# A change to a kernel

A Trainium2 kernel in Tile for eight cores. Each change is traced through the code before it is run; then its result is given, and at the end why.

## The inputs

From the reference program:

~~~python
kernel_name = 'mk_vit_tower_postln_d1_tok_img1024_r4_bcb6dd'
~~~

The reference program's inputs, by name, type and shape, before any split over the cores:

~~~text
x: bfloat16 [16, 3, 96, 96]
L0_tok_W: bfloat16 [256, 768]
L0_tok_b: bfloat16 [256]
L0_tok_cls_token: bfloat16 [1, 1, 256]
L0_tok_pos_embedding: bfloat16 [1, 37, 256]
L0_attn_ln1_g: bfloat16 [256]
L0_attn_ln1_b: bfloat16 [256]
L0_attn_ln2_g: bfloat16 [256]
L0_attn_ln2_b: bfloat16 [256]
L0_attn_q_U: bfloat16 [256, 16, 48]
L0_attn_q_V: bfloat16 [16, 48, 16]
L0_attn_q_b: bfloat16 [16, 16]
L0_attn_k_U: bfloat16 [256, 16, 48]
L0_attn_k_V: bfloat16 [16, 48, 16]
L0_attn_k_b: bfloat16 [16, 16]
L0_attn_v_U: bfloat16 [256, 16, 48]
L0_attn_v_V: bfloat16 [16, 48, 16]
L0_attn_v_b: bfloat16 [16, 16]
L0_attn_out_U: bfloat16 [256, 192]
L0_attn_out_V: bfloat16 [192, 256]
L0_attn_out_b: bfloat16 [256]
L0_attn_fc1_U: bfloat16 [256, 128]
L0_attn_fc1_V: bfloat16 [128, 1024]
L0_attn_fc1_b: bfloat16 [1024]
L0_attn_fc2_U: bfloat16 [1024, 128]
L0_attn_fc2_V: bfloat16 [128, 256]
L0_attn_fc2_b: bfloat16 [256]
L0_ffn_gate_w: bfloat16 [15, 256]
L0_ffn_fc1_w: bfloat16 [15, 512, 256]
L0_ffn_fc1_b: bfloat16 [15, 512]
L0_ffn_geglu_mult: bfloat16 [15, 256]
L0_ffn_fc2_w: bfloat16 [15, 256, 256]
L0_ffn_fc2_b: bfloat16 [15, 256]
L0_ffn_s_fc1_w: bfloat16 [1024, 256]
L0_ffn_s_fc1_b: bfloat16 [1024]
L0_ffn_s_geglu_mult: bfloat16 [512]
L0_ffn_s_fc2_w: bfloat16 [256, 512]
L0_ffn_s_fc2_b: bfloat16 [256]
~~~

## The kernel

This version passes the check below.

~~~python
import concourse.bass as bass
import concourse.tile as tile
from concourse import mybir
BF = mybir.dt.bfloat16
F32 = mybir.dt.float32
AL = mybir.AluOpType
AF = mybir.ActivationFunctionType
AX = mybir.AxisListType
NT = 74
S = 37
E = 15
def input_shard_spec():
    return {"x": (("core_a", "core_b", "hbm"), None, None, None)}
def kernel(tc, ins, outs):
    nc = tc.nc
    pe, dve, act, pool, sp = nc.tensor, nc.vector, nc.scalar, nc.gpsimd, nc.sync
    out = outs[0]
    from contextlib import ExitStack
    with ExitStack() as ctx:
        cst = ctx.enter_context(tc.sbuf_pool(name="cst", bufs=1))
        wk = ctx.enter_context(tc.sbuf_pool(name="wk", bufs=1))
        psH = ctx.enter_context(tc.psum_pool(name="psH", bufs=1))
        psW = ctx.enter_context(tc.psum_pool(name="psW", bufs=1))
        psB = ctx.enter_context(tc.psum_pool(name="psB", bufs=6))
        def C(shape, dt=BF, name=None):
            return cst.tile(shape, dt, name=name)
        def bank(name, shape=(128, 512), dt=F32):
            return psB.tile(list(shape), dt, name=name, tag="b")
        def mm(o, l, r, start=False, stop=False):
            pe.matmul(o, lhsT=l, rhs=r, start=start, stop=stop, skip_group_check=True)
        def row(name, k):
            a = ins[name][:]
            return a.rearrange("(a k) -> a k", a=k)
        zz = C([128, 256], BF, "zz")
        X = C([128, 2, S, 16], BF, "X")
        Wn = C([128, 2, 1024], BF, "Wn")
        ident = C([128, 128], BF, "ident")
        identf = C([128, 128], F32, "identf")
        UT, Vc, Vbd, Wf = {}, {}, {}, {}
        for n in "qkv":
            UT[n] = C([128, 6, 256], BF, "UT" + n)
            Vc[n] = C([128, 6, 16], BF, "Vc" + n)
            Vbd[n] = C([128, 6, 8, 16], BF, "Vbd" + n)
            Wf[n] = C([128, 2, 256], BF, "Wf" + n)
        RA = C([39, 256], BF, "RA")
        M = C([128, 3, 8], BF, "M")
        VR1 = C([8, 128], BF, "VR1")
        VR3 = C([4, 128], BF, "VR3")
        VR2 = C([102, 128], BF, "VR2")
        mh = C([128, 1], F32, "mh")
        bm = C([128, 8], F32, "bm")
        mask = C([128, S], BF, "mask")
        P = C([128, 16, 64], BF, "P")
        Vt = C([128, 2, 8, 32], BF, "Vt")
        UTp = C([96, 2, 16, 32], BF, "UTp")
        WO = C([128, 4, 256], BF, "WO")
        cb = wk.tile([NT, 16], BF, name="cb")
        RV = C([1, 256], BF, "RV")
        RB = C([2, 256], BF, "RB")
        RC = C([16, 256], BF, "RC")
        gw = C([E, 256], BF, "gw")
        oU = C([128, 2, 192], BF, "oU")
        oV = C([96, 2, 256], BF, "oV")
        f1U = C([128, 2, 128], BF, "f1U")
        f1V = C([128, 1024], BF, "f1V")
        f2U = C([128, 8, 128], BF, "f2U")
        FB = C([128, 8], BF, "FB")
        f2V = C([128, 256], BF, "f2V")
        S1T = C([128, 2, 1024], BF, "S1T")
        S2T = C([128, 4, 256], BF, "S2T")
        GR = ((0, 3), (3, 7), (7, 11), (11, 15))
        W1T = [C([128, 2, 512 * (e1 - e0)], BF, "W1T%d" % e0) for e0, e1 in GR]
        W2T = [C([128, 2, 256 * (e1 - e0)], BF, "W2T%d" % e0) for e0, e1 in GR]
        ME = C([128, 3, 8, 16], BF, "ME")
        wa = wk.tile([128, 2], F32, name="wa")
        SEL = C([39, 2, S], BF, "SEL")
        HS = C([16, 4, 4, 32], BF, "HS")
        WT = C([128, 8, 256], BF, "WT")
        xT1 = wk.tile([128, 2, 112], BF, name="xT1")
        xT2 = wk.tile([128, 2, NT], BF, name="xT2")
        order = ctx.enter_context(ExitStack())
        order.enter_context(tc.manual_schedule(engines={pe.engine, dve.engine, act.engine, pool.engine}))
        dve.memset(zz[:], 0.0)
        dve.memset(X[:, :, 0, :], 0.0)
        dve.memset(X[32:64, :, 1:S, :], 0.0)
        dve.memset(Wn[:, :, 768:1024], 0.0)
        dve.memset(X[96:128, :, 1:S, :], 0.0)
        sp.dma_start(out=Wn[:, :, 0:768], in_=ins["L0_tok_W"][:, :].rearrange("(a p) k -> p a k", p=128))
        def load_u(n):
            sp.dma_start_transpose(out=UT[n][:], in_=ins["L0_attn_%s_U" % n].rearrange("d h r -> d (h r)"))
        for c in range(3):
            for b in range(2):
                src = ins["x"][b, c].rearrange("(hp i) w -> i hp w", i=16)
                dst = X[16 * c:16 * c + 16, b, 1:S, :].rearrange("p (h w) j -> p h (w j)", h=6)
                (sp if b == 0 else act).dma_start(out=dst, in_=src)
        load_u("q")
        load_u("k")
        load_u("v")
        sp.dma_start(out=oU[:], in_=ins["L0_attn_out_U"].rearrange("(a p) m -> p a m", p=128))
        sp.dma_start(out=oV[:], in_=ins["L0_attn_out_V"].rearrange("(a p) m -> p a m", p=96))
        sp.dma_start(out=RB[0:1, :], in_=row("L0_attn_out_b", 1))
        sp.dma_start(out=RB[1:2, :], in_=row("L0_attn_fc2_b", 1))
        sp.dma_start_transpose(out=S1T[:], in_=ins["L0_ffn_s_fc1_w"][:, :])
        sp.dma_start(out=VR3[0:2, :], in_=row("L0_attn_ln2_g", 2))
        sp.dma_start(out=VR3[2:4, :], in_=row("L0_attn_ln2_b", 2))
        sp.dma_start(out=f1U[:], in_=ins["L0_attn_fc1_U"].rearrange("(a p) m -> p a m", p=128))
        sp.dma_start_transpose(out=S2T[:], in_=ins["L0_ffn_s_fc2_w"][:, :])
        sp.dma_start(out=f1V[:], in_=ins["L0_attn_fc1_V"][:, :])
        sp.dma_start(out=FB[:], in_=ins["L0_attn_fc1_b"].rearrange("(p f) -> p f", f=8))
        between = [
            ((f2U[:], ins["L0_attn_fc2_U"].rearrange("(p f) m -> p f m", f=8)), (f2V[:], ins["L0_attn_fc2_V"][:, :])),
            ((VR2[0:30, :], ins["L0_ffn_geglu_mult"].rearrange("e (a k) -> (e a) k", k=128)), (VR2[30:34, :], row("L0_ffn_s_geglu_mult", 4))),
            ((VR2[34:94, :], ins["L0_ffn_fc1_b"].rearrange("e (a k) -> (e a) k", k=128)), (VR2[94:102, :], row("L0_ffn_s_fc1_b", 8))),
            ((gw[:], ins["L0_ffn_gate_w"][:, :]), (RC[0:15, :], ins["L0_ffn_fc2_b"][:, :])),
            ((RC[15:16, :], row("L0_ffn_s_fc2_b", 1)),),
        ]
        for g, (e0, e1) in enumerate(GR):
            for t, w, o in ((W1T, "fc1", "e f d -> (e f) d"), (W2T, "fc2", "e d f -> (e d) f")):
                sp.dma_start_transpose(out=t[g][:], in_=ins["L0_ffn_%s_w" % w][e0:e1].rearrange(o))
                if between:
                    for dst, src in between.pop(0):
                        sp.dma_start(out=dst, in_=src)
        def load_v(n):
            pool.dma_start(out=Vc[n][:], in_=ins["L0_attn_%s_V" % n].rearrange("h r e -> (h r) e").rearrange("(c p) e -> p c e", p=128))
        idle = psW.tile([NT, 256], F32, name="idle")
        def keep(n):
            for k in range(n):
                mm(idle[:], zz[:, 0:NT], zz[:], start=True, stop=True)
        Hb = psH.tile([NT, 256], F32, name="Hb", tag="H")
        H = Hb[:]
        act.activation(out=wa[:, 0:1], in_=zz[:, 0:1], func=AF.Exp)
        pool.memset(ident[:], 0.0)
        pool.affine_select(out=ident[:], in_=ident[:], compare_op=AL.not_equal, fill=1.0, base=0,
                           pattern=[[-1, 128]], channel_multiplier=1)
        pool.dma_start(out=RA[37:38, :], in_=ins["L0_tok_cls_token"][0])
        pool.dma_start(out=RA[38:39, :], in_=row("L0_tok_b", 1))
        pool.dma_start(out=RA[0:37, :], in_=ins["L0_tok_pos_embedding"][0])
        load_v("q")
        pool.memset(M[:], 1.0)
        pool.affine_select(out=M[:], in_=M[:], compare_op=AL.is_ge, fill=0.0, base=0,
                           pattern=[[128, 3], [-48, 8]], channel_multiplier=1)
        pool.affine_select(out=M[:], in_=M[:], compare_op=AL.is_ge, fill=0.0, base=47,
                           pattern=[[-128, 3], [48, 8]], channel_multiplier=-1)
        load_v("k")
        pool.dma_start(out=VR1[0:2, :], in_=row("L0_attn_ln1_g", 2))
        pool.dma_start(out=VR1[2:4, :], in_=row("L0_attn_ln1_b", 2))
        pool.dma_start(out=VR1[4:6, :], in_=ins["L0_attn_q_b"].rearrange("(c h) e -> c (h e)", c=2))
        pool.dma_start(out=VR1[6:8, :], in_=ins["L0_attn_k_b"].rearrange("(c h) e -> c (h e)", c=2))
        load_v("v")
        pool.dma_start(out=RV[:], in_=ins["L0_attn_v_b"].rearrange("(a h) e -> a (h e)", a=1))
        pool.memset(mh[:], -0.5)
        pool.memset(bm[:], 1.0)
        pool.affine_select(out=bm[:], in_=bm[:], compare_op=AL.is_ge, fill=0.0, base=0,
                           pattern=[[-16, 8]], channel_multiplier=1)
        pool.affine_select(out=bm[:], in_=bm[:], compare_op=AL.is_ge, fill=0.0, base=15,
                           pattern=[[16, 8]], channel_multiplier=-1)
        pool.memset(mask[:], 0.0)
        for b in range(2):
            pool.affine_select(out=mask[64 * b:64 * b + 64, :], in_=mask[64 * b:64 * b + 64, :],
                               compare_op=AL.is_ge, fill=-4.0e9, base=0,
                               pattern=[[-1, S]], channel_multiplier=1)
        dve.tensor_tensor(out=SEL[:, :, 1:S], in0=ident[0:39, 1:S].unsqueeze(1).to_broadcast([39, 2, S - 1]),
                          in1=ident[0:39, 38:39].unsqueeze(1).to_broadcast([39, 2, S - 1]), op=AL.add)
        dve.tensor_tensor(out=SEL[:, :, 0], in0=ident[0:39, 0:1].to_broadcast([39, 2]),
                          in1=ident[0:39, 37:38].to_broadcast([39, 2]), op=AL.add)
        act.copy(out=identf[:], in_=ident[:])
        dve.memset(P[:], 0.0)
        dve.memset(Vt[:], 0.0)
        dve.memset(xT1[:, :, NT:112], 0.0)
        dve.tensor_copy(out=HS[:].rearrange("p c g e -> p (c g) e"), in_=ident[0:16, 0:16].unsqueeze(2).to_broadcast([16, 16, 32]))
        dve.memset(UTp[:], 0.0)
        dve.tensor_copy(out=ME[:], in_=M[:].unsqueeze(3).to_broadcast([128, 3, 8, 16]))
        def expand(n, eng):
            for h2 in range(2):
                eng.tensor_tensor(out=Vbd[n][:, 3 * h2:3 * h2 + 3],
                                  in0=Vc[n][:, 3 * h2:3 * h2 + 3, :].unsqueeze(2).to_broadcast([128, 3, 8, 16]),
                                  in1=ME[:], op=AL.mult)
        def fold(n):
            t = bank("uv")
            for a in range(2):
                for hf in range(2):
                    for c in range(3):
                        mm(t[:, a * 256 + hf * 128:a * 256 + hf * 128 + 128], UT[n][:, 3 * hf + c, a * 128:(a + 1) * 128],
                           Vbd[n][:, 3 * hf + c].rearrange("p h e -> p (h e)"), start=(c == 0), stop=(c == 2))
            act.copy(out=Wf[n][:].rearrange("p a k -> p (a k)"), in_=t[:])
        keep(12)
        for a in range(2):
            t = bank("wt_ps", (128, 8, 128), BF)
            wv = Wn[:, a, :].rearrange("p (q u j) -> p u j q", u=2, j=8)
            for j in range(8):
                for u in range(2):
                    pe.transpose(t[64 * u:64 * u + 64, j, :], wv[:, u, j], ident[:])
            if a == 0:
                dve.tensor_copy(out=WT[:, :, 0:128], in_=t[:])
                dve.tensor_copy(out=X[64:112, :, 1:S, 0:8], in_=X[0:48, :, 1:S, 8:16])
                expand("q", dve)
            else:
                act.copy(out=WT[:, 0:4, 128:256], in_=t[:, 0:4])
                dve.tensor_copy(out=WT[:, 4:8, 128:256], in_=t[:, 4:8])
        expand("k", dve)
        mm(H, SEL[:].rearrange("p b n -> p (b n)"), RA[:], start=True)
        fold("q")
        Xv = X[:].rearrange("p b n j -> p j (b n)")
        for j in range(8):
            mm(H, Xv[:, j, :], WT[:, j, :], stop=(j == 7))
        last = [None]
        def stats(src, nm):
            st = wk.tile([NT, 6], F32, name="st" + nm)
            mv = wk.tile([NT, 2], F32, name="mv" + nm)
            r = wk.tile([NT, 1], F32, name="r" + nm)
            ve = wk.tile([NT, 1], F32, name="ve" + nm)
            dve.bn_stats(out=st[:], in_=src)
            dve.bn_aggr(out=mv[:], in_=st[:])
            dve.tensor_scalar(out=ve[:], in0=mv[:, 1:2], scalar1=1e-5, scalar2=None, op0=AL.add)
            last[0] = pool.tensor_tensor(out=r[:], in0=ve[:], in1=mh[0:NT], op=AL.pow)
            hc = wk.tile([NT, 256], F32, name="hc" + nm)
            dve.tensor_scalar(out=hc[:], in0=src, scalar1=mv[:, 0:1], scalar2=None, op0=AL.subtract)
            return hc, r
        def norm_T(src, nm, between=None):
            hc, r = stats(src, nm)
            if between:
                between()
            dg = wk.tile([NT, NT], F32, name="dg" + nm)
            dve.tensor_scalar(out=dg[:], in0=identf[0:NT, 0:NT], scalar1=r[:], scalar2=None, op0=AL.mult)
            ts = [bank("nT%d" % a) for a in range(2)]
            for a in range(2):
                mm(ts[a][:, 0:NT], hc[:, a * 128:(a + 1) * 128], dg[:], start=True, stop=True)
            return ts, hc, dg
        def affine(ts, vc, xT):
            dve.tensor_scalar(out=xT[:, 0, 0:NT], in0=ts[0][:, 0:NT], scalar1=vc[:, 0:1],
                              scalar2=vc[:, 2:3], op0=AL.mult, op1=AL.add)
            act.activation(out=xT[:, 1, 0:NT], in_=ts[1][:, 0:NT], func=AF.Identity,
                           scale=vc[:, 1:2], bias=vc[:, 3:4])
        vc = C([128, 8], F32, "vc")
        vc3 = C([128, 4], F32, "vc3")
        kbm = C([128, 2, 8], BF, "kbm")
        fold("k")
        def mid1():
            t = bank("vr_ps", (128, 1024), BF)
            pe.transpose(t[:, 0:8], VR1[:], ident[0:8, 0:8])
            act.copy(out=vc[:], in_=t[:, 0:8])
        ts, hc1, _ = norm_T(H, "1", mid1)
        expand("v", dve)
        affine(ts, vc, xT1)
        keep(2)
        qk = {}
        for nm, c in (("k", 1), ("k", 0), ("q", 0), ("q", 1)):
            if (nm, c) == ("q", 1):
                t = qk["q", 0]
            else:
                t = bank("qk", (128, 2, 128))
            qk[nm, c] = t
            c_ = c if nm == "q" else 0
            for a in range(2):
                mm(t[:, c_, 0:NT], Wf[nm][:, a, c * 128:(c + 1) * 128], xT1[:, a, 0:NT], start=(a == 0), stop=(a == 1))
        ut = bank("ut_ps", (128, 1024), BF)
        for m in range(2):
            for a in range(2):
                pe.transpose(ut[0:96, m * 256 + a * 128:m * 256 + a * 128 + 128], oU[:, a, m * 96:(m + 1) * 96], ident[:])
        K1 = wk.tile([128, NT], BF, name="K1")
        KT = wk.tile([128, 16, NT], BF, name="KT")
        QT = wk.tile([128, 2, NT], BF, name="QT")
        act.copy(out=K1[:], in_=qk["k", 1][:, 0, 0:NT])
        dve.tensor_tensor(out=kbm[:], in0=vc[:, 6:8].unsqueeze(2).to_broadcast([128, 2, 8]),
                          in1=bm[:].unsqueeze(1).to_broadcast([128, 2, 8]), op=AL.mult)
        dve.tensor_tensor(out=KT[:, 0:8, :], in0=qk["k", 0][:, 0, 0:NT].unsqueeze(1).to_broadcast([128, 8, NT]),
                          in1=bm[:].unsqueeze(2).to_broadcast([128, 8, NT]), op=AL.mult)
        for c in range(2):
            act.activation(out=QT[:, c, :], in_=qk["q", 0][:, c, 0:NT], func=AF.Identity, bias=vc[:, 4 + c:5 + c])
        act.copy(out=UTp[:, :, :, 0:16], in_=ut[0:96, 0:512].rearrange("p (m h e) -> p m h e", m=2, e=16))
        pool.tensor_tensor(out=KT[:, 8:16, :], in0=K1[:].unsqueeze(1).to_broadcast([128, 8, NT]),
                           in1=bm[:].unsqueeze(2).to_broadcast([128, 8, NT]), op=AL.mult)
        pool.memset(cb[:, E:16], 1.0)
        scs = []
        for hf in range(2):
            sc = bank("sc", (128, 8, 64))
            scs.append(sc)
            mm(sc[:, :, 0:S], ident[:], mask[:].unsqueeze(1).to_broadcast([128, 8, S]), start=True)
        for hf in range(2):
            for b in range(2):
                mm(scs[hf][64 * b:64 * b + S, :, 0:S], QT[:, hf, b * S:(b + 1) * S],
                   kbm[:, hf, :].unsqueeze(2).to_broadcast([128, 8, S]))
        for hf in range(2):
            for b in range(2):
                mm(scs[hf][64 * b:64 * b + S, :, 0:S], QT[:, hf, b * S:(b + 1) * S],
                   KT[:, 8 * hf:8 * hf + 8, b * S:(b + 1) * S], stop=True)
        def Pv(hs):
            return P[:, hs, 0:S].rearrange("p (i q) n -> p q i n", q=2)
        sub = wk.tile([128, 16, S], F32, name="sub")
        mx = wk.tile([128, 16], F32, name="mx")
        PTt = wk.tile([128, 2, 4, 128], BF, name="PTt")
        sm = wk.tile([128, 16], F32, name="sm")
        rs = wk.tile([128, 16], F32, name="rs")
        for hf in range(2):
            hs = slice(8 * hf, 8 * hf + 8)
            sc = scs[hf]
            dve.tensor_reduce(out=mx[:, hs], in_=sc[:, :, 0:S], axis=AX.X, op=AL.max)
            dve.tensor_tensor(out=sub[:, hs, :], in0=sc[:, :, 0:S],
                              in1=mx[:, hs].unsqueeze(2).to_broadcast([128, 8, S]), op=AL.subtract)
        def softmax(hf):
            hs = slice(8 * hf, 8 * hf + 8)
            act.activation(out=Pv(hs), in_=sub[:, hs, :].rearrange("p (q i) n -> p q i n", q=2), func=AF.Exp, scale=0.25)
            dve.tensor_reduce(out=sm[:, hs].rearrange("p (q i) -> p q i", q=2), in_=Pv(hs), axis=AX.X, op=AL.add)
        wos = [None, None]
        def out_w(c2):
            t = bank("wo_ps")
            wos[c2] = t
            for c in range(2):
                for m in range(2):
                    mm(t[:, c * 256:c * 256 + 256], UTp[:, m, 8 * c2 + 4 * c:8 * c2 + 4 * c + 4, :].rearrange("p h e -> p (h e)"),
                       oV[:, m, :], start=(m == 0), stop=(m == 1))
        def probs_T(hf):
            tp = bank("pt_ps", (128, 8, 128), BF)
            for i in range(4):
                pe.transpose(tp[:, i, :], P[:, 8 * hf + 2 * i:8 * hf + 2 * i + 2, :].rearrange("p h n -> p (h n)"), ident[:])
            return tp
        softmax(0)
        fold("v")
        softmax(1)
        dve.reciprocal(out=rs[:], in_=sm[:])
        out_w(0)
        vp = bank("vp", (128, 2, 256))
        for b in range(2):
            for p in range(2):
                vo = vp[64 * p:64 * p + 64, b, 0:128]
                mm(vo, ident[0:1, 0:1].to_broadcast([1, 64]), RV[:].rearrange("d (f q k) -> d q f k", f=2, q=2)[:, p], start=True)
                for a in range(2):
                    mm(vo, xT1[:, a, b * S:b * S + 64],
                       Wf["v"][:, a, :].rearrange("d (f q k) -> d q f k", f=2, q=2)[:, p], stop=(a == 1))
        act.copy(out=Vt[:, :, :, 0:16], in_=vp[:, :, 0:128].rearrange("p b (h e) -> p b h e", e=16))
        tps = [probs_T(0), probs_T(1)]
        out_w(1)
        act.copy(out=PTt[:, 0], in_=tps[0][:, 0:4, :])
        dve.tensor_copy(out=PTt[:, 1], in_=tps[1][:, 0:4, :])
        rp = bank("rp")
        pe.transpose(rp[0:16, 0:128], rs[:], identf[:])
        rb = wk.tile([16, 128], BF, name="rb")
        act.copy(out=rb[:], in_=rp[0:16, 0:128])
        act.copy(out=WO[:, 0:2, :].rearrange("p c k -> p (c k)"), in_=wos[0][:])
        ctxp = [bank("cx%d" % p) for p in range(2)]
        for hf in range(2):
            for i in range(4):
                for p in range(2):
                    for b in range(2):
                        mm(ctxp[p][32 * i:32 * i + 32, (hf * 2 + b) * S:(hf * 2 + b + 1) * S],
                           Vt[64 * p:64 * p + S, b, 4 * hf + i, :],
                           PTt[64 * p:64 * p + S, hf, i, b * 64:b * 64 + S], start=True, stop=True)
        keep(3)
        Rp = bank("Rp")
        for c in range(4):
            mm(Rp[:, c * NT:(c + 1) * NT].rearrange("p (b n) -> p b n", b=2), HS[:, c].rearrange("p g e -> p (g e)"),
               rb[:].rearrange("p (b n) -> p b n", b=2)[:, :, 0:S], start=True, stop=True)
        Rs = wk.tile([128, 4, NT], F32, name="Rs")
        act.copy(out=Rs[:].rearrange("p c n -> p (c n)"), in_=Rp[:, 0:4 * NT])
        act.copy(out=WO[:, 2:4, :].rearrange("p c k -> p (c k)"), in_=wos[1][:])
        act.activation(out=wa[:, 1:2], in_=Rs[:, 3, 0:1], func=AF.Gelu_apprx_tanh)
        cT = wk.tile([128, 4, NT], BF, name="cT")
        for p in range(2):
            dve.tensor_tensor(out=cT[:, p::2, :], in0=ctxp[p][:, 0:2 * NT].rearrange("p (c n) -> p c n", c=2),
                              in1=Rs[:, p::2, :], op=AL.mult)
        mm(H, ident[0:2, 0:1].to_broadcast([2, NT]), RB[:])
        fv = []
        for q in range(2):
            t = bank("f1v", (128, 4, 128))
            fv.append(t)
            mm(t[:, :, 0:NT], ident[:], FB[:, 4 * q:4 * q + 4].unsqueeze(2).to_broadcast([128, 4, NT]), start=True)
        keep(3)
        for c in range(4):
            mm(H, cT[:, c, :], WO[:, c, :], stop=(c == 3))
        keep(8)
        vc2 = C([128, 102], F32, "vc2")
        gT = C([128, 2, E], F32, "gT")
        def mid2():
            t = bank("vr3_ps", (128, 1024), BF)
            pe.transpose(t[:, 0:4], VR3[:], ident[0:4, 0:4])
            act.copy(out=vc3[:], in_=t[:, 0:4])
        ts, _, _ = norm_T(H, "2", mid2)
        affine(ts, vc3, xT2)
        keep(2)
        t = bank("f1")
        for a in range(2):
            mm(t[:, 0:NT], f1U[:, a, :], xT2[:, a, 0:NT], start=(a == 0), stop=(a == 1))
        m1 = wk.tile([128, NT], BF, name="m1")
        dve.tensor_copy(out=m1[:], in_=t[:, 0:NT])
        mm(H, ident[0:2, 1:2].to_broadcast([2, NT]), RB[:])
        hm = wk.tile([128, 8, NT], BF, name="hm")
        for q in range(2):
            for k in range(4):
                f = 4 * q + k
                mm(fv[q][:, k, 0:NT], f1V[:, f::8], m1[:], stop=True)
            act.activation(out=hm[:, 4 * q:4 * q + 4, :], in_=fv[q][:, :, 0:NT], func=AF.Gelu_apprx_tanh)
        act.activation(out=wa[:, 1:2], in_=hm[:, 7, 0:1], func=AF.Gelu)
        mm(H, identf[0:NT, 0:NT], hc1[:])
        t = bank("f2u")
        for f in range(8):
            mm(t[:, 0:NT], f2U[:, f, :], hm[:, f, :], start=(f == 0), stop=(f == 7))
        m2 = wk.tile([128, NT], BF, name="m2")
        dve.tensor_copy(out=m2[:], in_=t[:, 0:NT])
        keep(2)
        mm(H, m2[:], f2V[:], stop=True)
        keep(8)
        def mid3():
            t = bank("vr2_ps", (128, 1024), BF)
            pe.transpose(t[:, 0:102], VR2[:], ident[0:102, 0:102])
            act.copy(out=vc2[:], in_=t[:, 0:102])
            t = bank("gw_ps", (128, 8, 128), BF)
            for a in range(2):
                pe.transpose(t[:, a, 0:E], gw[:, a * 128:(a + 1) * 128], ident[0:E, 0:E])
            act.copy(out=gT[:], in_=t[:, 0:2, 0:E])
            keep(4)
        ts, hc3, dg3 = norm_T(H, "3", mid3)
        h1b = wk.tile([128, 2, NT], BF, name="h1b")
        h1f = wk.tile([128, 2, NT], F32, name="h1f")
        dve.tensor_copy(out=h1f[:, 0, :], in_=ts[0][:, 0:NT])
        dve.tensor_copy(out=h1b[:, 0, :], in_=ts[0][:, 0:NT])
        act.copy(out=h1f[:, 1, :], in_=ts[1][:, 0:NT])
        act.copy(out=h1b[:, 1, :], in_=ts[1][:, 0:NT])
        keep(2)
        Y = H
        aT = wk.tile([128, 34, NT], BF, name="aT")
        uT = wk.tile([128, 34, NT], BF, name="uT")
        def place(u):
            g = next(g for g, (e0, e1) in enumerate(GR) if u < e1)
            return g, u - GR[g][0]
        def fc1(u):
            t = bank("fc", (128, 4, 128))
            for k in (2, 3, 0, 1):
                if k == 0:
                    r0 = 34 + 4 * u if u < E else 94 + 2 * (u - E)
                    mm(t[:, 0:2, 0:NT], VR2[:], ident[0:102, r0:r0 + 2].unsqueeze(2).to_broadcast([102, 2, NT]), start=True)
                if u < E:
                    g, i = place(u)
                    w = lambda a: W1T[g][:, a, i * 512 + k * 128:i * 512 + k * 128 + 128]
                else:
                    f0 = (u - E) * 2 + (k % 2) + 4 * (k // 2)
                    w = lambda a: S1T[:, a, f0 * 128:f0 * 128 + 128]
                for a in range(2):
                    mm(t[:, k, 0:NT], w(a), h1b[:, a, :], start=(a == 0 and k >= 2), stop=(a == 1))
            return t
        def glu(u, t):
            gl = wk.tile([128, 2, NT], BF, name="gl", bufs=4)
            for k in range(2):
                bg = 34 + 4 * u + 2 + k if u < E else 98 + 2 * (u - E) + k
                act.activation(out=gl[:, k, :], in_=t[:, 2 + k, 0:NT], func=AF.Gelu, bias=vc2[:, bg:bg + 1])
            dst = uT if u < E else aT
            for k in range(2):
                dve.scalar_tensor_tensor(out=dst[:, 2 * u + k, :], in0=t[:, k, 0:NT], scalar=vc2[:, 2 * u + k:2 * u + k + 1],
                                         in1=gl[:, k, :], op0=AL.mult, op1=AL.mult)
        def comb(u, eng=pool):
            return eng.tensor_tensor(out=aT[:, 2 * u:2 * u + 2, :], in0=uT[:, 2 * u:2 * u + 2, :],
                               in1=cB[:, u:u + 1, :].to_broadcast([128, 2, NT]), op=AL.mult)
        def fc2(u):
            for k in range(2):
                if u < E:
                    g, i = place(u)
                    w = W2T[g][:, k, i * 256:i * 256 + 256]
                else:
                    w = S2T[:, 2 * (u - E) + k, :]
                mm(Y, aT[:, 2 * u + k, :], w, start=(u == E and k == 0), stop=True)
        lg = bank("lg")
        for a in range(2):
            mm(lg[0:NT, 0:E], h1f[:, a, :], gT[:, a, :], start=(a == 0), stop=(a == 1))
        tS0 = fc1(E)
        tS1 = fc1(E + 1)
        L = lg[0:NT, 0:E]
        t8 = wk.tile([NT, 8], F32, name="t8")
        dve.max(out=t8[:], in_=L)
        nm = wk.tile([NT, 1], F32, name="nm")
        dve.tensor_scalar(out=nm[:], in0=t8[:, 0:1], scalar1=-0.5, scalar2=None, op0=AL.mult)
        glu(E, tS0)
        th = wk.tile([NT, E], F32, name="th")
        act.activation(out=th[:], in_=L, func=AF.Tanh, scale=0.5, bias=nm[:])
        den = wk.tile([NT, E], F32, name="den")
        dve.tensor_scalar(out=den[:], in0=th[:], scalar1=-1.0, scalar2=1.0, op0=AL.mult, op1=AL.add)
        rd = wk.tile([NT, E], F32, name="rd")
        dve.reciprocal(out=rd[:], in_=den[:])
        ex = wk.tile([NT, E], F32, name="ex")
        se = wk.tile([NT, 1], F32, name="se")
        dve.scalar_tensor_tensor(out=ex[:], in0=th[:], scalar=1.0, in1=rd[:], op0=AL.add, op1=AL.mult, accum_out=se[:])
        glu(E + 1, tS1)
        em = wk.tile([NT, E], F32, name="em")
        s3 = wk.tile([NT, 1], F32, name="s3")
        dve.scalar_tensor_tensor(out=em[:], in0=L, scalar=t8[:, 2:3], in1=ex[:], op0=AL.is_ge, op1=AL.mult, accum_out=s3[:])
        sd = wk.tile([NT, 1], F32, name="sd")
        dve.scalar_tensor_tensor(out=sd[:], in0=se[:], scalar=1e-20, in1=s3[:], op0=AL.mult, op1=AL.add)
        rr = wk.tile([NT, 1], F32, name="rr")
        dve.reciprocal(out=rr[:], in_=sd[:])
        dve.tensor_scalar(out=cb[:, 0:E], in0=em[:], scalar1=rr[:], scalar2=None, op0=AL.mult)
        t0 = fc1(0)
        t1 = fc1(1)
        fc2(E)
        fc2(E + 1)
        t = bank("cb_ps", (128, 1024), BF)
        pe.transpose(t[0:16, 0:NT], cb[:], ident[0:NT, 0:NT])
        combT = wk.tile([16, NT], BF, name="combT")
        dve.tensor_copy(out=combT[:], in_=t[0:16, 0:NT])
        glu(0, t0)
        glu(1, t1)
        t2 = fc1(2)
        cB = wk.tile([128, E, NT], BF, name="cB")
        for g in range(3):
            n = min(6, E - 6 * g)
            t = bank("cB_ps")
            for k in range(n):
                e = 6 * g + k
                mm(t[:, k * NT:(k + 1) * NT], ident[0:16, e:e + 1].to_broadcast([16, 128]), combT[:], start=True, stop=True)
            (dve.tensor_copy if g == 0 else act.copy)(out=cB[:, 6 * g:6 * g + n, :].rearrange("p e n -> p (e n)"), in_=t[:, 0:n * NT])
        mm(Y, combT[:], RC[:])
        mm(Y, dg3[:], hc3[:])
        glu(2, t2)
        comb(0)
        for u in range(3, E):
            t = fc1(u)
            fc2(u - 3)
            glu(u, t)
            comb(u - 2)
        tc.hold_ready_signals([list(range(8))], comb(E - 2).ins)
        comb(E - 1, dve)
        for u in range(E - 3, E):
            fc2(u)
        mine = wk.tile([NT, 256], BF, name="mine")
        hc4, r4 = stats(Y, "4")
        dve.tensor_scalar(out=mine[:], in0=hc4[:], scalar1=r4[:], scalar2=None, op0=AL.mult)
        order.close()
        every = wk.tile([NT, 8, 256], BF, name="every")
        with tc.issue_after(last[0].ins):
            with tc.collective(replica_groups=[list(range(8))], shared_outs=[every[:]], sems=1) as cc:
                (recv,) = cc.sems
                inc = cc.remote_dma_broadcast_einops(every[:], mine[:], remote_sem=recv, repeat="R p f -> S p R f")
                cc.wait_inc(recv, inc, acquire=[every[:]])
        sp.dma_start(out=out.rearrange("b s d -> (b s) d").rearrange("(r p) d -> p r d", p=NT), in_=every[:])
~~~

## The check

Each version is built for the chip and then run in the instruction-level simulator with its race detector on. The run must end, and the outputs must be finite and agree with the reference within bounds. A version can fail by a data race, a semaphore race, a deadlock, NaN or inf, wrong values, a read of memory that it has not written, or a refusal by the build. The simulator fills memory that was never written with NaN and refuses most reads of bytes that still belong to an earlier tile. Tile gives a tile its slot at its first write; tiles of one tag take their slots in the order in which the code first writes them, while other ready work may be reordered; a deadlock over slots is found when the kernel is built.

## Change 1, to the kernel above

~~~diff
--- before.py
+++ after.py
@@ -32,8 +32,8 @@
             a = ins[name][:]
             return a.rearrange("(a k) -> a k", a=k)
         zz = C([128, 256], BF, "zz")
-        X = C([128, 2, S, 16], BF, "X")
-        Wn = C([128, 2, 1024], BF, "Wn")
+        X = C([96, 2, S, 16], BF, "X")
+        Wn = C([128, 2, 768], BF, "Wn")
         ident = C([128, 128], BF, "ident")
         identf = C([128, 128], F32, "identf")
         UT, Vc, Vbd, Wf = {}, {}, {}, {}
@@ -74,45 +74,41 @@
         ME = C([128, 3, 8, 16], BF, "ME")
         wa = wk.tile([128, 2], F32, name="wa")
         SEL = C([39, 2, S], BF, "SEL")
-        HS = C([16, 4, 4, 32], BF, "HS")
-        WT = C([128, 8, 256], BF, "WT")
+        ones = C([128, 32], BF, "ones")
+        WT = C([96, 8, 256], BF, "WT")
         xT1 = wk.tile([128, 2, 112], BF, name="xT1")
         xT2 = wk.tile([128, 2, NT], BF, name="xT2")
         order = ctx.enter_context(ExitStack())
         order.enter_context(tc.manual_schedule(engines={pe.engine, dve.engine, act.engine, pool.engine}))
         dve.memset(zz[:], 0.0)
-        dve.memset(X[:, :, 0, :], 0.0)
-        dve.memset(X[32:64, :, 1:S, :], 0.0)
-        dve.memset(Wn[:, :, 768:1024], 0.0)
-        dve.memset(X[96:128, :, 1:S, :], 0.0)
-        sp.dma_start(out=Wn[:, :, 0:768], in_=ins["L0_tok_W"][:, :].rearrange("(a p) k -> p a k", p=128))
+        dve.memset(X[:, :, 0, 0:8], 0.0)
+        dve.memset(ident[:], 0.0)
+        sp.dma_start(out=Wn[:], in_=ins["L0_tok_W"][:, :].rearrange("(a p) k -> p a k", p=128))
         def load_u(n):
             sp.dma_start_transpose(out=UT[n][:], in_=ins["L0_attn_%s_U" % n].rearrange("d h r -> d (h r)"))
-        for c in range(3):
-            for b in range(2):
-                src = ins["x"][b, c].rearrange("(hp i) w -> i hp w", i=16)
-                dst = X[16 * c:16 * c + 16, b, 1:S, :].rearrange("p (h w) j -> p h (w j)", h=6)
-                (sp if b == 0 else act).dma_start(out=dst, in_=src)
+        pool.dma_start(out=RA[37:38, :], in_=ins["L0_tok_cls_token"][0])
+        pool.dma_start(out=RA[38:39, :], in_=row("L0_tok_b", 1))
+        pool.dma_start(out=RA[0:37, :], in_=ins["L0_tok_pos_embedding"][0])
+        Xf = X[:].rearrange("p b n j -> p b (n j)")
+        engs = [act, sp, act, sp, act, pool, sp, act, pool, sp, act, pool]
+        for b in range(2):
+            for u in range(2):
+                for c in range(3):
+                    src = ins["x"][b, c].rearrange("(hp i) w -> i hp w", i=16)
+                    dst = Xf[32 * c + u:32 * c + 32:2, b, 16 - 8 * u:592 - 8 * u].rearrange("p (h k) -> p h k", h=6)
+                    engs.pop(0).dma_start(out=dst, in_=src)
         load_u("q")
         load_u("k")
         load_u("v")
         sp.dma_start(out=oU[:], in_=ins["L0_attn_out_U"].rearrange("(a p) m -> p a m", p=128))
         sp.dma_start(out=oV[:], in_=ins["L0_attn_out_V"].rearrange("(a p) m -> p a m", p=96))
-        sp.dma_start(out=RB[0:1, :], in_=row("L0_attn_out_b", 1))
-        sp.dma_start(out=RB[1:2, :], in_=row("L0_attn_fc2_b", 1))
         sp.dma_start_transpose(out=S1T[:], in_=ins["L0_ffn_s_fc1_w"][:, :])
-        sp.dma_start(out=VR3[0:2, :], in_=row("L0_attn_ln2_g", 2))
-        sp.dma_start(out=VR3[2:4, :], in_=row("L0_attn_ln2_b", 2))
         sp.dma_start(out=f1U[:], in_=ins["L0_attn_fc1_U"].rearrange("(a p) m -> p a m", p=128))
         sp.dma_start_transpose(out=S2T[:], in_=ins["L0_ffn_s_fc2_w"][:, :])
         sp.dma_start(out=f1V[:], in_=ins["L0_attn_fc1_V"][:, :])
-        sp.dma_start(out=FB[:], in_=ins["L0_attn_fc1_b"].rearrange("(p f) -> p f", f=8))
         between = [
-            ((f2U[:], ins["L0_attn_fc2_U"].rearrange("(p f) m -> p f m", f=8)), (f2V[:], ins["L0_attn_fc2_V"][:, :])),
-            ((VR2[0:30, :], ins["L0_ffn_geglu_mult"].rearrange("e (a k) -> (e a) k", k=128)), (VR2[30:34, :], row("L0_ffn_s_geglu_mult", 4))),
-            ((VR2[34:94, :], ins["L0_ffn_fc1_b"].rearrange("e (a k) -> (e a) k", k=128)), (VR2[94:102, :], row("L0_ffn_s_fc1_b", 8))),
-            ((gw[:], ins["L0_ffn_gate_w"][:, :]), (RC[0:15, :], ins["L0_ffn_fc2_b"][:, :])),
-            ((RC[15:16, :], row("L0_ffn_s_fc2_b", 1)),),
+            ((f2U[:], ins["L0_attn_fc2_U"].rearrange("(p f) m -> p f m", f=8)),),
+            ((f2V[:], ins["L0_attn_fc2_V"][:, :]),),
         ]
         for g, (e0, e1) in enumerate(GR):
             for t, w, o in ((W1T, "fc1", "e f d -> (e f) d"), (W2T, "fc2", "e d f -> (e d) f")):
@@ -129,12 +125,8 @@
         Hb = psH.tile([NT, 256], F32, name="Hb", tag="H")
         H = Hb[:]
         act.activation(out=wa[:, 0:1], in_=zz[:, 0:1], func=AF.Exp)
-        pool.memset(ident[:], 0.0)
         pool.affine_select(out=ident[:], in_=ident[:], compare_op=AL.not_equal, fill=1.0, base=0,
                            pattern=[[-1, 128]], channel_multiplier=1)
-        pool.dma_start(out=RA[37:38, :], in_=ins["L0_tok_cls_token"][0])
-        pool.dma_start(out=RA[38:39, :], in_=row("L0_tok_b", 1))
-        pool.dma_start(out=RA[0:37, :], in_=ins["L0_tok_pos_embedding"][0])
         load_v("q")
         pool.memset(M[:], 1.0)
         pool.affine_select(out=M[:], in_=M[:], compare_op=AL.is_ge, fill=0.0, base=0,
@@ -167,7 +159,7 @@
         dve.memset(P[:], 0.0)
         dve.memset(Vt[:], 0.0)
         dve.memset(xT1[:, :, NT:112], 0.0)
-        dve.tensor_copy(out=HS[:].rearrange("p c g e -> p (c g) e"), in_=ident[0:16, 0:16].unsqueeze(2).to_broadcast([16, 16, 32]))
+        dve.memset(ones[:], 1.0)
         dve.memset(UTp[:], 0.0)
         dve.tensor_copy(out=ME[:], in_=M[:].unsqueeze(3).to_broadcast([128, 3, 8, 16]))
         def expand(n, eng):
@@ -184,25 +176,17 @@
                            Vbd[n][:, 3 * hf + c].rearrange("p h e -> p (h e)"), start=(c == 0), stop=(c == 2))
             act.copy(out=Wf[n][:].rearrange("p a k -> p (a k)"), in_=t[:])
         keep(12)
-        for a in range(2):
-            t = bank("wt_ps", (128, 8, 128), BF)
-            wv = Wn[:, a, :].rearrange("p (q u j) -> p u j q", u=2, j=8)
-            for j in range(8):
-                for u in range(2):
-                    pe.transpose(t[64 * u:64 * u + 64, j, :], wv[:, u, j], ident[:])
-            if a == 0:
-                dve.tensor_copy(out=WT[:, :, 0:128], in_=t[:])
-                dve.tensor_copy(out=X[64:112, :, 1:S, 0:8], in_=X[0:48, :, 1:S, 8:16])
-                expand("q", dve)
-            else:
-                act.copy(out=WT[:, 0:4, 128:256], in_=t[:, 0:4])
-                dve.tensor_copy(out=WT[:, 4:8, 128:256], in_=t[:, 4:8])
-        expand("k", dve)
-        mm(H, SEL[:].rearrange("p b n -> p (b n)"), RA[:], start=True)
-        fold("q")
+        wv = Wn[:].rearrange("p a (q j) -> p a j q", j=8)
+        for g in range(4):
+            t = bank("wt_ps", (128, 2, 256), BF)
+            for k in range(2):
+                for a in range(2):
+                    pe.transpose(t[0:96, k, a * 128:a * 128 + 128], wv[:, a, 2 * g + k], ident[:])
+            (dve.tensor_copy if g % 2 else act.copy)(out=WT[:, 2 * g:2 * g + 2, :], in_=t[0:96])
         Xv = X[:].rearrange("p b n j -> p j (b n)")
         for j in range(8):
-            mm(H, Xv[:, j, :], WT[:, j, :], stop=(j == 7))
+            mm(H, Xv[:, j, :], WT[:, j, :], start=(j == 0))
+        mm(H, SEL[:].rearrange("p b n -> p (b n)"), RA[:], stop=True)
         last = [None]
         def stats(src, nm):
             st = wk.tile([NT, 6], F32, name="st" + nm)
@@ -216,12 +200,14 @@
             hc = wk.tile([NT, 256], F32, name="hc" + nm)
             dve.tensor_scalar(out=hc[:], in0=src, scalar1=mv[:, 0:1], scalar2=None, op0=AL.subtract)
             return hc, r
-        def norm_T(src, nm, between=None):
+        def norm_T(src, nm, between=None, after=None):
             hc, r = stats(src, nm)
             if between:
                 between()
             dg = wk.tile([NT, NT], F32, name="dg" + nm)
             dve.tensor_scalar(out=dg[:], in0=identf[0:NT, 0:NT], scalar1=r[:], scalar2=None, op0=AL.mult)
+            if after:
+                after()
             ts = [bank("nT%d" % a) for a in range(2)]
             for a in range(2):
                 mm(ts[a][:, 0:NT], hc[:, a * 128:(a + 1) * 128], dg[:], start=True, stop=True)
@@ -234,15 +220,20 @@
         vc = C([128, 8], F32, "vc")
         vc3 = C([128, 4], F32, "vc3")
         kbm = C([128, 2, 8], BF, "kbm")
-        fold("k")
         def mid1():
+            expand("q", dve)
+            keep(6)
+            fold("q")
+            keep(2)
             t = bank("vr_ps", (128, 1024), BF)
             pe.transpose(t[:, 0:8], VR1[:], ident[0:8, 0:8])
             act.copy(out=vc[:], in_=t[:, 0:8])
-        ts, hc1, _ = norm_T(H, "1", mid1)
-        expand("v", dve)
+        def mid1b():
+            expand("k", dve)
+            fold("k")
+        ts, hc1, _ = norm_T(H, "1", mid1, mid1b)
         affine(ts, vc, xT1)
-        keep(2)
+        keep(1)
         qk = {}
         for nm, c in (("k", 1), ("k", 0), ("q", 0), ("q", 1)):
             if (nm, c) == ("q", 1):
@@ -271,26 +262,40 @@
         pool.tensor_tensor(out=KT[:, 8:16, :], in0=K1[:].unsqueeze(1).to_broadcast([128, 8, NT]),
                            in1=bm[:].unsqueeze(2).to_broadcast([128, 8, NT]), op=AL.mult)
         pool.memset(cb[:, E:16], 1.0)
-        scs = []
-        for hf in range(2):
-            sc = bank("sc", (128, 8, 64))
-            scs.append(sc)
+        for dst, src in ((RB[0:1, :], row("L0_attn_out_b", 1)), (RB[1:2, :], row("L0_attn_fc2_b", 1)),
+                         (VR3[0:2, :], row("L0_attn_ln2_g", 2)), (VR3[2:4, :], row("L0_attn_ln2_b", 2)),
+                         (FB[:], ins["L0_attn_fc1_b"].rearrange("(p f) -> p f", f=8)),
+                         (gw[:], ins["L0_ffn_gate_w"][:, :]),
+                         (VR2[0:30, :], ins["L0_ffn_geglu_mult"].rearrange("e (a k) -> (e a) k", k=128)),
+                         (VR2[30:34, :], row("L0_ffn_s_geglu_mult", 4)),
+                         (VR2[34:94, :], ins["L0_ffn_fc1_b"].rearrange("e (a k) -> (e a) k", k=128)),
+                         (VR2[94:102, :], row("L0_ffn_s_fc1_b", 8)),
+                         (RC[0:15, :], ins["L0_ffn_fc2_b"][:, :]), (RC[15:16, :], row("L0_ffn_s_fc2_b", 1))):
+            pool.dma_start(out=dst, in_=src)
+        scs = [bank("sc", (128, 8, 64)) for hf in range(2)]
+        for sc in scs:
             mm(sc[:, :, 0:S], ident[:], mask[:].unsqueeze(1).to_broadcast([128, 8, S]), start=True)
+        expand("v", dve)
         for hf in range(2):
             for b in range(2):
                 mm(scs[hf][64 * b:64 * b + S, :, 0:S], QT[:, hf, b * S:(b + 1) * S],
                    kbm[:, hf, :].unsqueeze(2).to_broadcast([128, 8, S]))
-        for hf in range(2):
             for b in range(2):
                 mm(scs[hf][64 * b:64 * b + S, :, 0:S], QT[:, hf, b * S:(b + 1) * S],
                    KT[:, 8 * hf:8 * hf + 8, b * S:(b + 1) * S], stop=True)
+        wos = [None, None]
+        def out_w(c2):
+            t = bank("wo_ps")
+            wos[c2] = t
+            for c in range(2):
+                for m in range(2):
+                    mm(t[:, c * 256:c * 256 + 256], UTp[:, m, 8 * c2 + 4 * c:8 * c2 + 4 * c + 4, :].rearrange("p h e -> p (h e)"),
+                       oV[:, m, :], start=(m == 0), stop=(m == 1))
         def Pv(hs):
             return P[:, hs, 0:S].rearrange("p (i q) n -> p q i n", q=2)
         sub = wk.tile([128, 16, S], F32, name="sub")
         mx = wk.tile([128, 16], F32, name="mx")
         PTt = wk.tile([128, 2, 4, 128], BF, name="PTt")
-        sm = wk.tile([128, 16], F32, name="sm")
-        rs = wk.tile([128, 16], F32, name="rs")
         for hf in range(2):
             hs = slice(8 * hf, 8 * hf + 8)
             sc = scs[hf]
@@ -300,24 +305,13 @@
         def softmax(hf):
             hs = slice(8 * hf, 8 * hf + 8)
             act.activation(out=Pv(hs), in_=sub[:, hs, :].rearrange("p (q i) n -> p q i n", q=2), func=AF.Exp, scale=0.25)
-            dve.tensor_reduce(out=sm[:, hs].rearrange("p (q i) -> p q i", q=2), in_=Pv(hs), axis=AX.X, op=AL.add)
-        wos = [None, None]
-        def out_w(c2):
-            t = bank("wo_ps")
-            wos[c2] = t
-            for c in range(2):
-                for m in range(2):
-                    mm(t[:, c * 256:c * 256 + 256], UTp[:, m, 8 * c2 + 4 * c:8 * c2 + 4 * c + 4, :].rearrange("p h e -> p (h e)"),
-                       oV[:, m, :], start=(m == 0), stop=(m == 1))
         def probs_T(hf):
             tp = bank("pt_ps", (128, 8, 128), BF)
             for i in range(4):
                 pe.transpose(tp[:, i, :], P[:, 8 * hf + 2 * i:8 * hf + 2 * i + 2, :].rearrange("p h n -> p (h n)"), ident[:])
             return tp
+        fold("v")
         softmax(0)
-        fold("v")
-        softmax(1)
-        dve.reciprocal(out=rs[:], in_=sm[:])
         out_w(0)
         vp = bank("vp", (128, 2, 256))
         for b in range(2):
@@ -328,36 +322,35 @@
                     mm(vo, xT1[:, a, b * S:b * S + 64],
                        Wf["v"][:, a, :].rearrange("d (f q k) -> d q f k", f=2, q=2)[:, p], stop=(a == 1))
         act.copy(out=Vt[:, :, :, 0:16], in_=vp[:, :, 0:128].rearrange("p b (h e) -> p b h e", e=16))
-        tps = [probs_T(0), probs_T(1)]
+        softmax(1)
+        tps = [probs_T(0)]
+        dve.tensor_copy(out=PTt[:, 0], in_=tps[0][:, 0:4, :])
         out_w(1)
-        act.copy(out=PTt[:, 0], in_=tps[0][:, 0:4, :])
+        act.copy(out=WO[:, 0:2, :].rearrange("p c k -> p (c k)"), in_=wos[0][:])
+        tps.append(probs_T(1))
         dve.tensor_copy(out=PTt[:, 1], in_=tps[1][:, 0:4, :])
-        rp = bank("rp")
-        pe.transpose(rp[0:16, 0:128], rs[:], identf[:])
-        rb = wk.tile([16, 128], BF, name="rb")
-        act.copy(out=rb[:], in_=rp[0:16, 0:128])
-        act.copy(out=WO[:, 0:2, :].rearrange("p c k -> p (c k)"), in_=wos[0][:])
+        act.copy(out=WO[:, 2:4, :].rearrange("p c k -> p (c k)"), in_=wos[1][:])
+        act.activation(out=wa[:, 1:2], in_=P[:, 15, 0:1], func=AF.Gelu_apprx_tanh)
         ctxp = [bank("cx%d" % p) for p in range(2)]
+        smp = [bank("sm%d" % p) for p in range(2)]
         for hf in range(2):
-            for i in range(4):
-                for p in range(2):
+            for p in range(2):
+                for i in range(4):
+                    mm(smp[p][32 * i:32 * i + 32, hf * NT:(hf + 1) * NT].rearrange("p (b n) -> p b n", b=2), ones[64 * p:64 * p + S, :],
+                       PTt[64 * p:64 * p + S, hf, i, :].rearrange("p (b n) -> p b n", b=2)[:, :, 0:S], start=True, stop=True)
+            for p in range(2):
+                for i in range(4):
                     for b in range(2):
                         mm(ctxp[p][32 * i:32 * i + 32, (hf * 2 + b) * S:(hf * 2 + b + 1) * S],
                            Vt[64 * p:64 * p + S, b, 4 * hf + i, :],
                            PTt[64 * p:64 * p + S, hf, i, b * 64:b * 64 + S], start=True, stop=True)
-        keep(3)
-        Rp = bank("Rp")
-        for c in range(4):
-            mm(Rp[:, c * NT:(c + 1) * NT].rearrange("p (b n) -> p b n", b=2), HS[:, c].rearrange("p g e -> p (g e)"),
-               rb[:].rearrange("p (b n) -> p b n", b=2)[:, :, 0:S], start=True, stop=True)
-        Rs = wk.tile([128, 4, NT], F32, name="Rs")
-        act.copy(out=Rs[:].rearrange("p c n -> p (c n)"), in_=Rp[:, 0:4 * NT])
-        act.copy(out=WO[:, 2:4, :].rearrange("p c k -> p (c k)"), in_=wos[1][:])
-        act.activation(out=wa[:, 1:2], in_=Rs[:, 3, 0:1], func=AF.Gelu_apprx_tanh)
+        Rs = wk.tile([128, 2, 2 * NT], F32, name="Rs")
         cT = wk.tile([128, 4, NT], BF, name="cT")
         for p in range(2):
+            dve.reciprocal(out=Rs[:, p], in_=smp[p][:, 0:2 * NT])
+        for p in range(2):
             dve.tensor_tensor(out=cT[:, p::2, :], in0=ctxp[p][:, 0:2 * NT].rearrange("p (c n) -> p c n", c=2),
-                              in1=Rs[:, p::2, :], op=AL.mult)
+                              in1=Rs[:, p].rearrange("p (c n) -> p c n", c=2), op=AL.mult)
         mm(H, ident[0:2, 0:1].to_broadcast([2, NT]), RB[:])
         fv = []
         for q in range(2):
@@ -365,7 +358,7 @@
             fv.append(t)
             mm(t[:, :, 0:NT], ident[:], FB[:, 4 * q:4 * q + 4].unsqueeze(2).to_broadcast([128, 4, NT]), start=True)
         keep(3)
-        for c in range(4):
+        for c in (0, 2, 1, 3):
             mm(H, cT[:, c, :], WO[:, c, :], stop=(c == 3))
         keep(8)
         vc2 = C([128, 102], F32, "vc2")
@@ -375,14 +368,15 @@
             pe.transpose(t[:, 0:4], VR3[:], ident[0:4, 0:4])
             act.copy(out=vc3[:], in_=t[:, 0:4])
         ts, _, _ = norm_T(H, "2", mid2)
+        mm(H, ident[0:2, 1:2].to_broadcast([2, NT]), RB[:])
+        mm(H, identf[0:NT, 0:NT], hc1[:])
         affine(ts, vc3, xT2)
-        keep(2)
         t = bank("f1")
         for a in range(2):
             mm(t[:, 0:NT], f1U[:, a, :], xT2[:, a, 0:NT], start=(a == 0), stop=(a == 1))
         m1 = wk.tile([128, NT], BF, name="m1")
         dve.tensor_copy(out=m1[:], in_=t[:, 0:NT])
-        mm(H, ident[0:2, 1:2].to_broadcast([2, NT]), RB[:])
+        keep(2)
         hm = wk.tile([128, 8, NT], BF, name="hm")
         for q in range(2):
             for k in range(4):
@@ -390,7 +384,7 @@
                 mm(fv[q][:, k, 0:NT], f1V[:, f::8], m1[:], stop=True)
             act.activation(out=hm[:, 4 * q:4 * q + 4, :], in_=fv[q][:, :, 0:NT], func=AF.Gelu_apprx_tanh)
         act.activation(out=wa[:, 1:2], in_=hm[:, 7, 0:1], func=AF.Gelu)
-        mm(H, identf[0:NT, 0:NT], hc1[:])
+        keep(3)
         t = bank("f2u")
         for f in range(8):
             mm(t[:, 0:NT], f2U[:, f, :], hm[:, f, :], start=(f == 0), stop=(f == 7))
@@ -398,7 +392,7 @@
         dve.tensor_copy(out=m2[:], in_=t[:, 0:NT])
         keep(2)
         mm(H, m2[:], f2V[:], stop=True)
-        keep(8)
+        keep(6)
         def mid3():
             t = bank("vr2_ps", (128, 1024), BF)
             pe.transpose(t[:, 0:102], VR2[:], ident[0:102, 0:102])
@@ -407,7 +401,6 @@
             for a in range(2):
                 pe.transpose(t[:, a, 0:E], gw[:, a * 128:(a + 1) * 128], ident[0:E, 0:E])
             act.copy(out=gT[:], in_=t[:, 0:2, 0:E])
-            keep(4)
         ts, hc3, dg3 = norm_T(H, "3", mid3)
         h1b = wk.tile([128, 2, NT], BF, name="h1b")
         h1f = wk.tile([128, 2, NT], F32, name="h1f")
@@ -460,43 +453,59 @@
         lg = bank("lg")
         for a in range(2):
             mm(lg[0:NT, 0:E], h1f[:, a, :], gT[:, a, :], start=(a == 0), stop=(a == 1))
-        tS0 = fc1(E)
-        tS1 = fc1(E + 1)
+        tS = [fc1(E), fc1(E + 1), fc1(0), fc1(1)]
+        units = [E, E + 1, 0, 1]
+        def gelus(u, t):
+            gl = wk.tile([128, 2, NT], BF, name="gl", bufs=6)
+            for k in range(2):
+                bg = 34 + 4 * u + 2 + k if u < E else 98 + 2 * (u - E) + k
+                act.activation(out=gl[:, k, :], in_=t[:, 2 + k, 0:NT], func=AF.Gelu, bias=vc2[:, bg:bg + 1])
+            return gl
+        def times(u, t, gl, k):
+            dst = uT if u < E else aT
+            dve.scalar_tensor_tensor(out=dst[:, 2 * u + k, :], in0=t[:, k, 0:NT], scalar=vc2[:, 2 * u + k:2 * u + k + 1],
+                                     in1=gl[:, k, :], op0=AL.mult, op1=AL.mult)
         L = lg[0:NT, 0:E]
         t8 = wk.tile([NT, 8], F32, name="t8")
         dve.max(out=t8[:], in_=L)
         nm = wk.tile([NT, 1], F32, name="nm")
         dve.tensor_scalar(out=nm[:], in0=t8[:, 0:1], scalar1=-0.5, scalar2=None, op0=AL.mult)
-        glu(E, tS0)
         th = wk.tile([NT, E], F32, name="th")
         act.activation(out=th[:], in_=L, func=AF.Tanh, scale=0.5, bias=nm[:])
+        g = [gelus(u, t) for u, t in zip(units, tS)]
         den = wk.tile([NT, E], F32, name="den")
         dve.tensor_scalar(out=den[:], in0=th[:], scalar1=-1.0, scalar2=1.0, op0=AL.mult, op1=AL.add)
         rd = wk.tile([NT, E], F32, name="rd")
         dve.reciprocal(out=rd[:], in_=den[:])
+        times(E, tS[0], g[0], 0)
         ex = wk.tile([NT, E], F32, name="ex")
         se = wk.tile([NT, 1], F32, name="se")
         dve.scalar_tensor_tensor(out=ex[:], in0=th[:], scalar=1.0, in1=rd[:], op0=AL.add, op1=AL.mult, accum_out=se[:])
-        glu(E + 1, tS1)
+        times(E, tS[0], g[0], 1)
         em = wk.tile([NT, E], F32, name="em")
         s3 = wk.tile([NT, 1], F32, name="s3")
         dve.scalar_tensor_tensor(out=em[:], in0=L, scalar=t8[:, 2:3], in1=ex[:], op0=AL.is_ge, op1=AL.mult, accum_out=s3[:])
+        times(E + 1, tS[1], g[1], 0)
         sd = wk.tile([NT, 1], F32, name="sd")
         dve.scalar_tensor_tensor(out=sd[:], in0=se[:], scalar=1e-20, in1=s3[:], op0=AL.mult, op1=AL.add)
+        times(E + 1, tS[1], g[1], 1)
         rr = wk.tile([NT, 1], F32, name="rr")
         dve.reciprocal(out=rr[:], in_=sd[:])
+        times(0, tS[2], g[2], 0)
         dve.tensor_scalar(out=cb[:, 0:E], in0=em[:], scalar1=rr[:], scalar2=None, op0=AL.mult)
-        t0 = fc1(0)
-        t1 = fc1(1)
+        times(0, tS[2], g[2], 1)
+        times(1, tS[3], g[3], 0)
         fc2(E)
         fc2(E + 1)
+        mm(Y, dg3[:], hc3[:])
+        t2 = fc1(2)
         t = bank("cb_ps", (128, 1024), BF)
         pe.transpose(t[0:16, 0:NT], cb[:], ident[0:NT, 0:NT])
         combT = wk.tile([16, NT], BF, name="combT")
         dve.tensor_copy(out=combT[:], in_=t[0:16, 0:NT])
-        glu(0, t0)
-        glu(1, t1)
-        t2 = fc1(2)
+        times(1, tS[3], g[3], 1)
+        t3 = fc1(3)
+        glu(2, t2)
         cB = wk.tile([128, E, NT], BF, name="cB")
         for g in range(3):
             n = min(6, E - 6 * g)
@@ -506,17 +515,17 @@
                 mm(t[:, k * NT:(k + 1) * NT], ident[0:16, e:e + 1].to_broadcast([16, 128]), combT[:], start=True, stop=True)
             (dve.tensor_copy if g == 0 else act.copy)(out=cB[:, 6 * g:6 * g + n, :].rearrange("p e n -> p (e n)"), in_=t[:, 0:n * NT])
         mm(Y, combT[:], RC[:])
-        mm(Y, dg3[:], hc3[:])
-        glu(2, t2)
+        glu(3, t3)
         comb(0)
-        for u in range(3, E):
+        comb(1)
+        for u in range(4, E):
             t = fc1(u)
-            fc2(u - 3)
+            fc2(u - 4)
             glu(u, t)
             comb(u - 2)
         tc.hold_ready_signals([list(range(8))], comb(E - 2).ins)
         comb(E - 1, dve)
-        for u in range(E - 3, E):
+        for u in range(E - 4, E):
             fc2(u)
         mine = wk.tile([NT, 256], BF, name="mine")
         hc4, r4 = stats(Y, "4")
~~~

### Trace

**1. The diff in order.**
- `X` goes to 96 partitions, `Wn` to 768 columns, `WT` to 96 partitions; `HS` goes and `ones` [128,32] comes.
- The memsets of `X` shrink to `X[:, :, 0, 0:8]`; `ident` is cleared on VectorE; the three `RA` loads move up.
- `x` arrives in 12 DMAs on act, sp and pool, with a partition step of 2. Twelve small loads move to the middle of the pool queue.
- Four `wt_ps` banks replace two. `H` starts at j==0 and `SEL` comes last.
- `expand`/`fold` of q, k and v move; `norm_T` gains `after`.
- Score matmuls are reordered. `sm`, `rs`, `rb`, `rp` and `Rp` go; `smp` and a new `Rs` come.
- `H` additions and `keep` counts move.
- The gate section uses `gelus`/`times`, tag `gl` with `bufs=6`. The `fc2` lag becomes 4.

**2. Does X hold what WT expects?** The destination is `Xf[32 * c + u:32 * c + 32:2, b, 16 - 8 * u:592 - 8 * u]`: 16 partitions 32c+2i+u and 576 elements, split 6 by 96, matching the source [16,6,96].
- u=0: image element 0 lands at flat 16, which is n=1, j=0.
- u=1: image element 8 lands at 8+8=16, again n=1, j=0. The last patch, n=36, has j 0..7 at flat 576..583, the end of the range.

So X[32c+2i+u, b, n, j] for j<8 is pixel 16w+8u+j. In `Wn`, column c·256+i·16+8u+j equals q·8+j with q=32c+2i+u. The two agree, with 96 values of q.

**3. Is any unwritten byte of X read?** `Xv[:, j, :]` runs only j 0..7. For n=0 those bytes are the memset's; u=1 DMAs start at flat 8, so they do not touch them. Unwritten bytes are n=0, j 8..15 on even partitions and n=36, j 8..15 on odd ones; no j reaches them. Memset and DMAs are disjoint. `(b n)` merges, since b steps 592 = 37·16.

**4. Is a partition step of 2 legal?** The step is in dim 0 of a DMA. The Trainium skill's DMA page says the DGE takes the partition from dim 0 and faults later dims that step partitions; here the later dims stay inside a row. The one-row-step rule is stated for compute engines, and compute reads `X` with step 1. `engs` has 12 entries for 2·2·3 pops. The Trainium skill does not say that a dim 0 step of 2 is refused, so a small doubt stays.

**5. Weight transposes.** `wv[:, a, 2 * g + k]` is [128,96]; the output `t[0:96, k, a*128:...]` is [96,128] bf16, unit step and even. Each bank holds 1 KiB. Four banks out of six; the copies alternate act and dve and cover `WT` 0..7.

**6. H.** The first write is j=0 with start, seven more accumulate, and `SEL` adds last. Both `bn_stats` and the centring read H after that. The moved `mm(H, ident[0:2, 1:2]...)` and `hc1` adds stand after the nT matmuls, which need `hc` and `dg`; so H has been read by the second norm before they land. The math is the same sum.

**7. Folds in the first norm.** dve order: stats, expand q, `dg`, expand k, affine. PE order: fold q, `vr_ps`, fold k, nT. act order: Wf q, vc, Wf k, affine. Each consumer follows its producer, and no engine waits on its own later work. Expand v precedes `fold("v")` on PE, with Tile's dependency between them.

**8. Softmax sums.** `Pv` puts head 4q+i of a half into slot 2i+q, so `PTt[64p+key, hf, i, 64b+query]` is head 8hf+4p+i. The `ones` matmul contracts keys 64p..64p+36 and writes 32 equal rows at 32i, columns hf·74+b·37+query. `ctxp[p]` uses rows 32i and columns (2hf+b)·37, the same positions. `cT[:, p::2]` index hf matches `Rs[:, p]` split c=2. All 128 rows and 148 columns of each `smp` are written before `reciprocal`. The mask keeps key ≤ query, so each sum includes the maximum's exp(0)=1 and no reciprocal divides by zero. `tensor_tensor` has one PSUM input, `Rs` being SBUF.

**9. Do row tiles collide in a bank?** Row position 64p writes only `smp[p]` and `ctxp[p]`, so each bank sees one row tile, as the PSUM page of the Trainium skill requires. Each start clears bits only, and none of these groups accumulates.

**10. Slots, middle part.** First writes: sc0, sc1, uv, wo0, vp, pt0, then wo1 (needs a release: sc0 by dve `sub`), pt1 (sc1), sm0, sm1, cx0, cx1. The releases of uv, wo0, vp and pt0 are act or dve copies written before the sums, independent of later PE work. Then f1v twice takes the wo1 and pt1 slots, whose copies are also earlier. `vr3_ps` needs a release of sm0, by the reciprocal. No cycle.

**11. Slots, gate part.** nT0, nT1, lg, fcE, fcE+1, fc0 fill six. fc1 takes nT0's slot and t2 takes nT1's, both freed by the `h1f`/`h1b` copies. cb_ps takes fcE's, freed at `times(E, tS[0], g[0], 1)`. t3 takes lg's, freed at `em`. The three cB banks take fcE+1's, fc0's and cb_ps's; the last is freed by the `combT` copy, which precedes on dve and needs no later PE result. fc1(4) takes fc1(1)'s, freed by `times(1, tS[3], g[3], 1)` before.

**12. Pipeline trips.** u=4: fc2(0), comb(2). u=9: fc2(5), comb(7). u=14: fc2(10), comb(12). Then comb(13), comb(14), fc2(11..14). comb(0) and comb(1) stand before the loop; every fc2 follows its comb. `start` is only at fc2(E); `dg3·hc3` follows it, so nothing is cleared away.

**13. Names.** `g` is a list until `times(1, tS[3], g[3], 1)`; `for g in range(3)` rebinds it after the last use. `place` has its own `g`.

**14. `gl` with bufs 6 and 4 under one tag.** Could that stall or be refused? With only four slots, glu(2) would need the first slot, freed by `times(E, ..., 1)`, earlier on dve. So neither count stalls. Whether the builder refuses differing counts is not in the printed lines.

**15. Moved small loads.** `VR2` rows 0:30, 30:34, 34:94, 94:102 are all loaded; `RB`, `VR3`, `FB`, `gw`, `RC` are complete, written before their reads in program order. Nothing on PE blocks the pool queue in a circle: KT's pool half needs only K1. The SBUF total shrinks.

**16. Weighing.** The riskiest new access is the stepped X load, closed by the range `16 - 8 * u:592 - 8 * u` with reads of j<8 only. Residual doubts are the step of 2 and the two `gl` counts, both matters of build refusal. Nothing traced yields a fault, so a pass is expected.

Verdict before the run: it passes the check (chance of passing: 83 in 100).

### Result

The version was refused by the build.

~~~text
AssertionError: In a pool, same tags must have the same bufs, align_bytes and offset, but bufs 4 != 6 or align_bytes 32 != 32 or offset None != None for gl
~~~

## Trying a fix

Step 14 of the trace already raised this fault as an open point: it saw tag gl with counts 6 and 4 and left the builder's answer unknown. The message's 4 is the bufs of glu, its 6 that of gelus; align_bytes 32 and offset None agree, so only the counts need matching.

~~~diff
--- before.py
+++ after.py
@@ -432,5 +432,5 @@
             return t
         def glu(u, t):
-            gl = wk.tile([128, 2, NT], BF, name="gl", bufs=4)
+            gl = wk.tile([128, 2, NT], BF, name="gl", bufs=6)
             for k in range(2):
                 bg = 34 + 4 * u + 2 + k if u < E else 98 + 2 * (u - E) + k
~~~

With 6 in both helpers, every gl tile of the pool has the same bufs, so this assertion cannot fire again. The two extra slots cost 2 times 2 times 74 times 2 bytes per partition, about 592 before padding, less than the change saves by narrowing Wn and dropping HS. More slots add no wait. What remains is a fault that the early refusal hid, such as the stepped loads of X or the order over PSUM slots. Chance of passing: 82 in 100.

The patched version passed the check.

The run confirms that equal counts on the tag let the build through and that the rest of the change passes the simulator with its race detector; the patched version was not run on a chip. The patch cures the fault for the check. It adds no order and keeps the whole change, giving up only two slots of SBUF. The code shows no other `gl` allocation to mend.

## Why change 1 failed

Within one pool a tag is one set of slots, so every allocation of it that runs has to ask for the same `bufs`; the rule is the build's own assertion. Both helpers run, `gelus` first and then `glu(2, t2)`. Before the change `glu` held the one allocation line of `gl`, so there was nothing for its count to disagree with.

On a chip. The build refuses this version, so no program exists and nothing reaches a chip.

The trace in hindsight. Step 14 went wrong in its weighing. It saw the two counts under one tag, then closed with "Whether the builder refuses differing counts is not in the printed lines" and went on towards a pass. It raised refusal but worked out only the stalls. Two `wk.tile` lines, both named `gl` and both reached, give contradictory sizes for one shared set of slots; that was enough to rank refusal first.

Step 16 then listed this beside the partition step of 2 as residual doubts, without ranking them. Its close, "Nothing traced yields a fault", does not hold: step 14 had traced the two counts that the build refuses. The patched version passes with the stepped loads, so that doubt is settled for the build and the simulator.

Step 10's slot order starts at the score banks and so leaves out the earlier ones, those of `fold("q")` and `fold("k")` among them; it finds no cycle, and the patched version builds.

To carry over. When a change adds an allocation under a tag, or a name that serves as the tag, already used in the same pool, compare `bufs`, `align_bytes` and `offset` at every allocation of that tag which runs; by the message the build wants all three equal.
